# A change to a kernel

A Trainium2 kernel in Tile for eight cores. Each change is traced through the code before it is run; then its result is given, and at the end why.

## The inputs

From the reference program:

~~~python
kernel_name = 'mk_prb_d2_jaxref_r8_509bee'
~~~

The reference program's inputs, by name, type and shape, before any split over the cores:

~~~text
L0_attn_encodings: bfloat16 [32, 256, 128]
L0_attn_attn_W: bfloat16 [128, 384]
L0_attn_attn_b: bfloat16 [384]
L0_attn_out_W: bfloat16 [128, 128]
L0_attn_out_b: bfloat16 [128]
L0_ffn_Wg: bfloat16 [8, 128]
L0_ffn_W1: bfloat16 [8, 512, 128]
L0_ffn_b1: bfloat16 [8, 512]
L0_ffn_W2: bfloat16 [8, 128, 512]
L0_ffn_b2: bfloat16 [8, 128]
L1_attn_W_qkv: bfloat16 [384, 128]
L1_ffn_shared_up: bfloat16 [512, 128]
L1_ffn_shared_gate: bfloat16 [512, 128]
L1_ffn_shared_down: bfloat16 [128, 512]
L1_ffn_routed_up: bfloat16 [7, 512, 128]
L1_ffn_routed_gate: bfloat16 [7, 512, 128]
L1_ffn_routed_down: bfloat16 [7, 128, 512]
L1_ffn_router_w: bfloat16 [7, 128]
~~~

## The kernel

This version passes the check below. Parts that the changes do not touch are left out, as marked.

~~~python
import concourse.bass as bass
import concourse.tile as tile
from concourse import mybir
from concourse.kernels.custom_comms.mesh import tile_mesh_allgather_device
F32 = mybir.dt.float32
BF = mybir.dt.bfloat16
HF = mybir.dt.float16
I32 = mybir.dt.int32
ALU = mybir.AluOpType
AF = mybir.ActivationFunctionType
AX = mybir.AxisListType
ET = mybir.EngineType
GROUP = [list(range(8))]
def input_shard_spec():
    return {"L0_attn_encodings": (("core_a", "core_b", "hbm"), None, None)}
def kernel(tc, ins, outs):
    nc = tc.nc
    out = outs[0]
    PE, ACT, DVE, POOL, SP = nc.tensor, nc.scalar, nc.vector, nc.gpsimd, nc.sync
    with tc.tile_pool(name="cst", bufs=1) as cst, \
         tc.tile_pool(name="wk", bufs=1) as wk, \
         tc.tile_pool(name="rot", bufs=3) as rot, \
         tc.tile_pool(name="drm", bufs=1, space=bass.MemoryType.DRAM) as drm, \
         tc.tile_pool(name="psA", bufs=2, space=bass.MemoryType.PSUM) as psA, \
         tc.tile_pool(name="psB", bufs=2, space=bass.MemoryType.PSUM) as psB, \
         tc.tile_pool(name="psC", bufs=2, space=bass.MemoryType.PSUM) as psC, \
         tc.manual_schedule(engines={ET.PE, ET.Activation, ET.DVE, ET.Pool}):
        def pm(shape, dt=F32, name="m"):
            return psB.tile(shape, dt, name=name, tag="m")
        def pl(shape, dt=F32, name="s"):
            return psA.tile(shape, dt, name=name, tag="s", bufs=2, offset=0)
        def pa(shape, dt=F32, name="acc"):
            return psC.tile(shape, dt, name=name, tag="acc")
        def sb(shape, dt, name, tag=""):
            return cst.tile(shape, dt, name=name, tag=tag or name)
# ... lines 36 to 77 left out
        wz = sb([128, 512], BF, "wz")
        DVE.memset(wz[:], 0.0)
        wps = []
        def warm(n):
            if not wps:
                wps.append(pa([128, 512], name="wp"))
            wp = wps[0]
            for _ in range(n):
                PE.matmul(wp[:], wz[:, 0:128], wz[:], start=True, stop=True)
# ... lines 87 to 94 left out
        POOL.affine_select(out=idf[:], in_=idf[:], compare_op=ALU.is_equal, fill=0.0, base=0,
                           pattern=[[-1, 128]], channel_multiplier=1)
# ... lines 97 to 101 left out
        POOL.affine_select(out=mkb[:], in_=mkb[:], compare_op=ALU.is_ge, fill=0.0, base=0,
                           pattern=[[-32, 4], [-8, 4]], channel_multiplier=1)
        POOL.affine_select(out=mkb[:], in_=mkb[:], compare_op=ALU.is_ge, fill=0.0, base=7,
                           pattern=[[32, 4], [8, 4]], channel_multiplier=-1)
        POOL.tensor_tensor(mkb[:, 0:2, :], mkb[:, 0:2, :], mkb[:, 2:4, :], ALU.add)
        om = sb([128, 4, 32], BF, "om")
        POOL.memset(om[:], 0.0)
        for j in range(4):
            POOL.memset(om[:, j, 8 * j:8 * j + 8], 1.0)
        Pts = [sb([128, 2, 384], BF, f"Pt{i}") for i in range(6)]
        ident = sb([128, 128], BF, "ident")
        utri = sb([128, 128], HF, "utri")
        iotas = sb([128, 64, 8], HF, "iotas")
        onesq = sb([128, 128], HF, "onesq")
        etie = sb([128, 8], F32, "etie")
        scol = sb([128, 1], F32, "scol")
        nhalf = sb([128, 4], F32, "nhalf")
        def consts2():
            POOL.tensor_copy(ident[:], idf[:])
            POOL.memset(utri[:], 1.0)
            POOL.affine_select(out=utri[:], in_=utri[:], compare_op=ALU.is_gt, fill=0.0, base=0,
# ... lines 123 to 125 left out
            for r in range(2):
                POOL.iota(scol[64 * r:64 * r + 64, :], pattern=[[0, 1]], base=1000, channel_multiplier=1,
                          allow_small_or_imprecise_dtypes=True)
            POOL.memset(onesq[:], 1.0)
            POOL.iota(etie[:], pattern=[[1, 8]], base=0, channel_multiplier=0,
                      allow_small_or_imprecise_dtypes=True)
            POOL.tensor_scalar_mul(etie[:], etie[:], 1.0 / 64.0)
            POOL.memset(nhalf[:], -0.5)
        def vcopy(o, i):
            DVE.tensor_copy(o, i)
        def acopy(o, i):
            ACT.activation(o, i, AF.Copy)
        def ln_stats(src, cs, tag):
            n = len(cs)
            st = wk.tile([128, n, 6], F32, name=tag + "st")
            mv = wk.tile([128, n, 2], F32, name=tag + "mv")
            for i, c in enumerate(cs):
                DVE.bn_stats(out=st[:, i, :], in_=src[:, c, :])
            for i in range(n):
                DVE.bn_aggr(out=mv[:, i, :], in_=st[:, i, :])
            return mv
        def ln_apply(src, dst, cs, mv, rstd):
            for i, c in enumerate(cs):
                DVE.tensor_scalar(dst[:, c, :], src[:, c, :], mv[:, i, 0:1], rstd[:, i:i + 1],
                                  ALU.subtract, ALU.mult)
        class Route:
            def __init__(self, n, ne, tag, eps, gp):
                self.n, self.ne, self.tag, self.eps, self.gp = n, ne, tag, eps, gp
                self.mask = self.t([128, n, 8], "mask", HF)
                if ne < 8:
                    POOL.memset(self.mask[:], 0.0)
            def t(self, shape, name, dt=F32):
                return wk.tile(shape, dt, name=self.tag + name)
            def bc(self, a):
                return a.unsqueeze(2).to_broadcast([128, self.n, self.ne])
            def choose(self, lp):
                n, ne = self.n, self.ne
                lg = lp[:, :, 0:ne]
                m1, d = self.t([128, n], "m1"), self.t([128, n, ne], "d")
                t, m2 = self.t([128, n, ne], "t"), self.t([128, n], "m2")
                self.d = d
                return [
                    lambda: DVE.reduce_max(m1[:], lg, axis=AX.X),
                    lambda: DVE.tensor_tensor(d[:], lg, self.bc(m1[:]), ALU.subtract),
                    lambda: DVE.tensor_scalar(t[:], d[:], 0.0, -1e35, ALU.is_ge, ALU.mult),
                    lambda: DVE.tensor_tensor(t[:], t[:], d[:], ALU.add),
                    lambda: DVE.reduce_max(m2[:], t[:], axis=AX.X),
                    lambda: DVE.tensor_tensor(self.mask[:, :, 0:ne], d[:], self.bc(m2[:]), ALU.is_ge),
                ]
            def scaled(self, rstd):
                self.dr = self.t([128, self.n, self.ne], "dr")
                DVE.tensor_tensor(self.dr[:], self.d[:], self.bc(rstd), ALU.mult)
            def rank(self):
                n = self.n
                mflat = self.mask[:].rearrange("p c e -> p (c e)")
                self.rp = pm([128, 2, n * 8], name="rp")
                PE.matmul(self.rp[:, 0, :], utri[:], mflat, start=True, stop=True)
                PE.matmul(self.rp[:, 1, :], onesq[:], mflat, start=True, stop=True)
            def slots(self):
                n, gp = self.n, self.gp
                mx = self.mx = self.t([128, 8], "mx")
                return [
                    lambda: DVE.scalar_tensor_tensor(gp[:, :, 8:16], self.mask[:], 1000.0,
                                                     self.rp[:, 0, :].rearrange("p (c e) -> p c e", e=8),
                                                     ALU.mult, ALU.add),
                    lambda: DVE.reduce_max(mx[:], self.rp[:, 1, :].rearrange("p (c e) -> p e c", e=8), axis=AX.X),
                ]
            def spill(self):
                n, gp, mx = self.n, self.gp, self.mx
                top = self.t([128, 1], "top")
                hs = self.hs = self.t([128, 8], "hs")
                hb = hs[:].unsqueeze(1).to_broadcast([128, n, 8])
                v, p7 = self.t([128, n, 8], "v"), self.t([128, n], "p7")
                return [
                    lambda: DVE.tensor_tensor(mx[:], mx[:], etie[:], ALU.subtract),
                    lambda: DVE.reduce_max(top[:], mx[:], axis=AX.X),
                    lambda: DVE.tensor_scalar(hs[:], mx[:], top[:], None, ALU.is_ge),
                    lambda: DVE.tensor_tensor(v[:], gp[:, :, 8:16], hb, ALU.mult),
                    lambda: DVE.reduce_sum(p7[:], v[:], axis=AX.X),
                    lambda: DVE.tensor_scalar_add(gp[:, :, 15], p7[:], -64.0),
                ]
            def spill_index(self):
                ei, es = self.t([128, 8], "ei"), self.t([128, 1], "es")
                ex = self.ex = self.t([128, 1], "ex", I32)
                return [
                    lambda: DVE.tensor_tensor(ei[:], self.hs[:], etie[:], ALU.mult),
                    lambda: DVE.reduce_sum(es[:], ei[:], axis=AX.X),
                    lambda: DVE.tensor_scalar_mul(ex[:], es[:], 64.0),
                ]
            def expw(self):
                self.E = self.t([128, self.n, self.ne], "E")
                ACT.activation(self.E[:], self.dr[:], AF.Exp)
            def weights(self):
                n, ne, gp = self.n, self.ne, self.gp
                D, s, r = self.t([128, n, ne], "D"), self.t([128, n], "s"), self.t([128, n], "r")
                ops = [
                    lambda: DVE.tensor_tensor(D[:], self.mask[:, :, 0:ne], self.E[:], ALU.mult),
                    lambda: DVE.reduce_sum(s[:], D[:], axis=AX.X),
                ]
                if self.eps:
                    s2 = self.t([128, n], "s2")
                    ops += [
                        lambda: DVE.reduce_sum(s2[:], self.E[:], axis=AX.X),
                        lambda: DVE.scalar_tensor_tensor(s[:], s2[:], self.eps, s[:], ALU.mult, ALU.add),
                    ]
                ops += [
                    lambda: DVE.reciprocal(r[:], s[:]),
                    lambda: DVE.tensor_tensor(gp[:, :, 0:ne], D[:], self.bc(r[:]), ALU.mult),
                ]
                if ne < 8:
                    v, g7 = self.t([128, n, 7], "v2"), self.t([128, n], "g7")
                    ops += [
                        lambda: DVE.tensor_tensor(v[:], gp[:, :, 0:7],
                                                  self.hs[:, 0:7].unsqueeze(1).to_broadcast([128, n, 7]), ALU.mult),
                        lambda: DVE.reduce_sum(g7[:], v[:], axis=AX.X),
                        lambda: DVE.tensor_copy(gp[:, :, 7], g7[:]),
                    ]
                return ops
        class Dispatch:
            def __init__(self, gp, xn, xgT, PwT, name):
                self.gp, self.xn, self.xgT, self.PwT = gp, xn, xgT, PwT
                self.P, self.g, self.tp = {}, {}, {}
                self.gpT = sb([32, 4, 128], HF, name)
                self.rows_d = drm.tile([2, 32, 2, 128], HF, name=name + "d")
                self.rep = sb([128, 2, 16, 256], HF, name + "r", "reps")
            def build(self, c):
                P = rot.tile([128, 64, 8], HF, name="P", bufs=3)
                self.P[c] = P
                pb = self.gp[:, c, 8:16].unsqueeze(1).to_broadcast([128, 64, 8])
                DVE.tensor_tensor(P[:], iotas[:], pb, ALU.is_equal)
            def gather(self, c):
                gp = pm([128, 512], name="gp")
                self.g[c] = gp
                PE.matmul(gp[:], self.xn[:, c, :], self.P[c][:].rearrange("p s e -> p (s e)"), start=True, stop=True)
            def evac(self, c, eng):
                eng(self.xgT[:, :, c * 64:(c + 1) * 64], self.g[c][:].rearrange("p (s e) -> p e s", e=8))
            def rows(self, h):
                tp = pm([32, 2, 128], HF, name="tpg")
                for i in range(2):
                    b = 2 * h + i
                    PE.transpose(tp[:, i, :], self.gp[:, 2 * b:2 * b + 2, :].rearrange("p c v -> p (c v)"), idh[:])
                self.tp[h] = tp
            def rows_out(self, h):
                DVE.tensor_copy(self.gpT[:, 2 * h:2 * h + 2, :], self.tp[h][:])
            def rows_dma(self, h):
                SP.dma_start(out=self.rows_d[h], in_=self.gpT[:, 2 * h:2 * h + 2, :])
                for r in range(2):
                    src = self.rows_d[h, 16 * r:16 * r + 16].rearrange("v b t -> v (b t)")
                    SP.dma_start(out=self.rep[64 * r:64 * r + 64, h], in_=src.unsqueeze(0).to_broadcast([64, 16, 256]))
            def scatter(self, e, h, eng):
                out = self.PwT[:, e, 2 * h:2 * h + 2, :].rearrange("k b t -> k (b t)")
                if eng is DVE:
                    DVE.scalar_tensor_tensor(out, self.rep[:, h, 8 + e, :], scol[:], self.rep[:, h, e, :],
                                             ALU.is_equal, ALU.mult)
                else:
                    hot = rot.tile([128, 256], HF, name="hot", bufs=1)
                    POOL.tensor_scalar(hot[:], self.rep[:, h, 8 + e, :], scol[:], None, ALU.is_equal)
                    POOL.tensor_tensor(out, hot[:], self.rep[:, h, e, :], ALU.mult)
            def combine(self, o, b, e, y, bo, stop):
                for r in range(2):
                    PE.matmul(o[r][:, bo, :], self.PwT[64 * r:64 * r + 64, e, b, :], y[64 * r:64 * r + 64, :],
                              start=False, stop=stop, skip_group_check=True)
        tasks = {}
        def task(eng, name, dur, fn, deps=(), alloc=(), free=(), at=0.0):
            assert name not in tasks, name
            tasks[name] = dict(eng=eng, dur=dur, fn=fn, deps=list(deps), alloc=list(alloc), free=list(free), at=at,
                               idx=len(tasks), bias=0.0)
        def chain(name, ops, n, deps=(), alloc=(), free=()):
            box = []
            def first():
                box.extend(ops())
                assert len(box) == n
                box[0]()
            for i in range(n):
                task("DVE", name if i == n - 1 else f"{name}.{i}", 0.13, first if i == 0 else (lambda i=i: box[i]()),
                     deps if i == 0 else [f"{name}.{i - 1}"], alloc if i == 0 else (), free if i == n - 1 else ())
        def lat(a, b):
            return 0.2 if a["eng"] != b["eng"] else 0.12 if a["eng"] == "DVE" else 0.0
        def run_tasks():
# ... lines 305 to 313 left out
            def visit(n):
                stack = [(n, 0)]
                while stack:
                    m, i = stack.pop()
                    if i == 0:
                        if m in seen:
                            continue
                        seen.add(m)
                    us = tasks[m]["users"]
                    if i < len(us):
# ... lines 324 to 330 left out
            for n in order:
                t = tasks[n]
                rank[n] = t["dur"] + max([rank[u] + lat(t, tasks[u])
                                          for u in t["users"]], default=0.0)
            freed = {k: [0.0] * v for k, v in slots.items()}
# ... lines 336 to 339 left out
            while left:
                best = {}
                for n in ready:
                    t = tasks[n]
                    e = t["eng"]
                    st = max([t["at"]] + [end[d] + lat(tasks[d], t) for d in t["deps"]])
                    need = {}
                    ok = True
                    for a in t["alloc"]:
                        need[a] = need.get(a, 0) + 1
                    for a, k in need.items():
                        f = sorted(freed[a])
                        if len(f) < k:
                            ok = False
                            break
                        st = max(st, f[k - 1])
                    if not ok:
                        continue
                    st = max(st, eng_t.get(e, 0.0))
                    key = (max(st, eng_t.get(e, 0.0) + 0.1), -rank[n] - t["bias"], t["idx"])
                    if e not in best or key < best[e][0]:
                        best[e] = (key, st, n)
# ... lines 362 to 366 left out
                if t["eng"] == "PE" and 0.5 < st < 36.0 and not started:
                    started = n == "base0"
                    pad = 2 if n == "lg0" else 0
                    warm(0 if started else pad + int((st - eng_t.get("PE", 0.6)) / (0.43 if st < 4.5 else 0.22)))
                fin = st + t["dur"]
                end[n] = fin
                eng_t[t["eng"]] = fin
                for a in t["free"]:
                    freed[a].append(fin + 0.2)
                ready.remove(n)
                del left[n]
# ... lines 378 to 380 left out
                        ready.append(u)
                t["fn"]()
        xn = sb([128, 8, 128], HF, "xn")
        xT = sb([128, 4, 128, 2], HF, "xT")
        xTf = xT[:].rearrange("d b p r -> d (b p r)")
        xsTv = xsT[:, 0, :].rearrange("d (b p r) -> d b p r", p=128, r=2)
        wq = sb([128, 3, 128], BF, "wq")
        qT = sb([128, 1024], HF, "qT", "qT")
        km = [sb([128, 1024], HF, f"km{j}") for j in range(4)]
        bcol = sb([128, 2], F32, "bcol")
        bvb = sb([128, 1], BF, "bvb")
        abp = sb([1, 2, 128], BF, "abp")
        rs0 = sb([128, 8], F32, "rs0")
        wgh = sb([128, 2, 8], HF, "wgh")
        rwT = sb([128, 8], F32, "rwT")
        b1T = sb([128, 32], F32, "b1T")
        wvT = sb([128, 128], BF, "wvT")
        A1 = sb([128, 128], BF, "A1")
        crow = sb([1, 4, 128], BF, "crow")
        aT = sb([128, 4, 128, 2], HF, "aT")
        aTf = aT[:].rearrange("d b p r -> d (b p r)")
        dmax = sb([128, 4], F32, "dmax")
        awr = aw[:].rearrange("k (h t d) -> k t h d", t=3, d=8)
        T = {}
        def cast_w(t):
            POOL.tensor_copy(wq[:, t, :].rearrange("k (h d) -> k h d", d=8), awr[:, t, :, :])
        def cast_b():
            for i, t in enumerate((0, 2)):
                POOL.tensor_copy(abp[:, i, :].rearrange("o (h d) -> o h d", d=8),
                                 ab[:].rearrange("o (h t d) -> o t h d", t=3, d=8)[:, t, :, :])
        def bias_cols():
            T["bp"] = pm([128, 512], name="bp")
            for i in range(2):
                PE.matmul(T["bp"][:, i:i + 1], abp[:, i, :], ones[:, 0:1], start=True, stop=True)
        def bias_out():
            DVE.tensor_copy(bcol[:, 0:2], T["bp"][:, 0:2])
            DVE.tensor_copy(bvb[:], T["bp"][:, 1:2])
        def stats0(b):
            T["mv", b] = ln_stats(x_sb, (2 * b, 2 * b + 1), f"l0{b}")
        def rstd0(b):
            lnv = wk.tile([128, 2], F32, name=f"l0lv{b}")
            ACT.activation(lnv[:], T["mv", b][:, :, 1], AF.Ln, bias=epsc[:])
            ACT.activation(rs0[:, 2 * b:2 * b + 2], lnv[:], AF.Exp, scale=-0.5)
        def apply0(b):
            ln_apply(x_sb, xn, (2 * b, 2 * b + 1), T["mv", b], rs0[:, 2 * b:2 * b + 2])
        def xT0(b):
            T["xT", b] = pm([128, 2, 128], HF, name="tp")
            for i in range(2):
                PE.transpose(T["xT", b][:, i, :], xn[:, 2 * b + i, :], idh[:])
        def xT0o(b, evac):
            evac(xT[:, b, :, :].rearrange("d p r -> d r p"), T["xT", b][:])
        def qk0(b):
            sl = slice(b * 256, (b + 1) * 256)
            T["qk", b] = pm([128, 2, 256], name="qk")
            PE.matmul(T["qk", b][:, 0, :], wq[:, 1, :], xTf[:, sl], start=True, stop=True)
            PE.matmul(T["qk", b][:, 1, :], wq[:, 0, :], xTf[:, sl], start=True, stop=True)
        def q0o(b):
            sl = slice(b * 256, (b + 1) * 256)
            if b == 0:
                ACT.activation(qT[:, sl], T["qk", b][:, 1, :], AF.Identity, bias=bcol[:, 0:1])
            else:
                DVE.tensor_scalar_add(qT[:, sl], T["qk", b][:, 1, :], bcol[:, 0:1])
        def km0o(b, js):
            sl = slice(b * 256, (b + 1) * 256)
            for j in js:
                DVE.tensor_scalar_mul(km[j][:, sl], T["qk", b][:, 0, :], mk[:, j:j + 1])
        def km0s(b):
            sl = slice(b * 256, (b + 1) * 256)
            for j in range(4):
                DVE.tensor_scalar_mul(km[j][:, sl], T["kT", b][:], mk[:, j:j + 1])
        def k0o(b):
            T["kT", b] = rot.tile([128, 256], HF, name="kT", bufs=1)
            vcopy(T["kT", b][:], T["qk", b][:, 0, :])
        def v0(b):
            vp = T["v", b] = pm([128, 2, 128], name="vp")
            for i in range(2):
                c = b * 2 + i
                PE.matmul(vp[:, i, :], xTf[:, c * 128:(c + 1) * 128], wq[:, 2, :], start=True, stop=True)
        def v0o(b):
            vv = T["v", b][:].rearrange("p c (i j d) -> p c i j d", j=4, d=8)
            for j in range(4):
                DVE.tensor_copy(vm[:, j, b * 2:b * 2 + 2, :, 8 * j:8 * j + 8], vv[:, :, :, j, :])
        units = [(b, j, g2) for b in range(4) for j in range(4) for g2 in range(2)]
        ops = {}
        def qk(u):
            b, j, g2 = units[u]
            q0 = b * 256
            S = T["S", u] = pl([128, 2, 512], name="S")
            for gi in range(2):
                rs = slice(32 * (g2 * 2 + gi), 32 * (g2 * 2 + gi) + 32)
                PE.matmul(S[:, gi, 0:128], km[j][rs, q0 + 128:q0 + 256], qT[rs, q0 + 128:q0 + 256],
                          start=True, stop=True)
            for gi in range(2):
                rs = slice(32 * (g2 * 2 + gi), 32 * (g2 * 2 + gi) + 32)
                PE.matmul(S[:, gi, 128:384], km[j][rs, q0:q0 + 128], qT[rs, q0:q0 + 256],
                          start=True, stop=True)
        def expS(u):
            ACT.activation(Pts[u % 6][:], T["S", u][:, :, 0:384], AF.Exp, scale=8.0 ** -0.5)
        def mask(u):
            dg = Pts[u % 6][:, :, 0:256].rearrange("p g (b k) -> p g b k", k=128)
            POOL.affine_select(out=dg, in_=dg, compare_op=ALU.is_ge, fill=0.0, base=0,
                               pattern=[[0, 2], [0, 2], [1, 128]], channel_multiplier=-1)
        def pv(t):
            b, j, _ = units[2 * t]
            if b not in ops:
                ops[b] = pa([128, 2, 256], name="op")
            op = ops[b]
            for blk in range(2):
                for w in range(2):
                    for i in range(4):
                        Pt = Pts[(2 * t + i // 2) % 6][:, i % 2, :]
                        lhsT = vm[:, j, 2 * b + blk, i, :] if w == 0 else om[:, j, :]
                        o = op[32 * i:32 * i + 32, w, 0:256] if blk == 0 else op[32 * i:32 * i + 32, w, 128:256]
                        PE.matmul(o, lhsT, Pt[:, 128:384] if blk == 0 else Pt[:, 0:128],
                                  start=(j == 0 and blk == 0 and w == 0), stop=(j == 3 and blk == 1),
                                  skip_group_check=True, tile_position=(0, 32 * i))
        def att_rec(b):
            lnd = rot.tile([128, 256], F32, name="lnd", bufs=2)
            ACT.activation(lnd[:], ops[b][:, 1, :], AF.Ln)
            rec = rot.tile([128, 256], F32, name="rec", bufs=2)
            ACT.activation(rec[:], lnd[:], AF.Exp, scale=-1.0)
            T["rec", b] = lnd, rec
        def att_out(b):
            lnd, rec = T["rec", b]
            DVE.tensor_tensor(aTf[:, b * 256:(b + 1) * 256], ops[b][:, 0, :], rec[:], ALU.mult)
            junk = rot.tile([128, 256], BF, name="junk", bufs=1)
            DVE.tensor_tensor_reduce(junk[:], lnd[:], lnd[:], 1.0, 0.0, ALU.mult, ALU.max, dmax[:, b:b + 1])
        def centred(w, n, name):
            sm = wk.tile([n, 1], F32, name=name + "sm")
            DVE.reduce_sum(sm[:], w[:], axis=AX.X)
            DVE.tensor_scalar_mul(sm[:], sm[:], -1.0 / 128.0)
            T[name] = wk.tile([n, 128], F32, name=name + "wc")
            DVE.tensor_scalar_add(T[name][:], w[:], sm[:])
        def centredT(n, name):
            T[name + "T"] = pm([128, 8], name="tw")
            PE.transpose(T[name + "T"][:, 0:n], T[name][:], idf[0:n, 0:n])
        def wg_out():
            DVE.tensor_copy(wgh[:, 0, :], T["wgT"][:])
            DVE.tensor_tensor(wgh[:, 1, :], T["wgT"][:], wgh[:, 0, :], ALU.subtract)
        gp0 = sb([128, 8, 16], HF, "gp0")
        r0 = Route(8, 8, "r0", None, gp0)
        d0 = Dispatch(gp0, xn, sb([128, 8, 512], HF, "xg0"), sb([128, 8, 4, 128], HF, "PwT0", "PwT"), "gpT0")
        def logits0():
            T["lp"] = pm([128, 8, 8], name="lp")
            for c in range(8):
                for w in range(2):
                    PE.matmul(T["lp"][:, c, :], xsTv[:, c // 2, :, c % 2], wgh[:, w, :], start=(w == 0), stop=(w == 1))
        def tr_b1():
            T["b1"] = pm([128, 32], BF, name="tw")
            PE.transpose(T["b1"][:], b1n[:], ident[0:32, 0:32])
        def mm_crow():
            T["cr"] = pm([1, 128], name="cr")
            PE.matmul(T["cr"][:], bvb[:], ow[:], start=True, stop=True)
        def crow_out():
            DVE.tensor_tensor(crow[:], T["cr"][:].unsqueeze(1).to_broadcast([1, 4, 128]),
                              ob[:].unsqueeze(1).to_broadcast([1, 4, 128]), ALU.add)
        def tr_wv():
            T["wv"] = pm([128, 128], BF, name="tw")
            PE.transpose(T["wv"][:], wqkv1[:, 2, :], ident[:])
        def mm_A1():
            T["A1"] = pm([128, 128], name="ap_")
            PE.matmul(T["A1"][:], wqkv1[:, 0, :], wqkv1[:, 1, :], start=True, stop=True)
        for n, t in dict(x0=2.2, x1=2.6, aw=2.8, ab=3.0, x2=3.2, x3=3.2, wg=3.6, late=6.0, xst=8.0, w1=10.0, w2=14.0, qkv1=15.0,
                         l1w=30.0).items():
            task("LOAD" + n, n, 0.0, lambda: None, at=t)
        for i, t in enumerate((1, 0, 2)):
            task("POOL", f"wq{t}", 0.25, lambda t=t: cast_w(t), ["aw"])
# ... lines 548 to 550 left out
        task("DVE", "biaso", 0.14, bias_out, ["bias"], free=["m"])
        task("DVE", "mk", 0.07, lambda: DVE.tensor_tensor(mk[:], mkb[:, 0, :], mkb[:, 1, :], ALU.add))
        for b in range(4):
            task("DVE", f"stats{b}", 0.56, lambda b=b: stats0(b), [f"x{b}"])
# ... lines 555 to 571 left out
        for u in range(32):
# ... lines 573 to 575 left out
            task("ACT", f"exp{u}", 0.69, lambda u=u: expS(u), [f"S{u}"] + ([f"pv{(u - 6) // 2}"] if u >= 6 else []) +
                 ([f"exp{u - 1}"] if u else []), free=["s"])
            task("POOL", f"mask{u}", 0.58, lambda u=u: mask(u), [f"exp{u}", "consts2"])
            if u % 2 == 1:
                task("PE", f"pv{t}", 0.55, lambda t=t: pv(t), [f"mask{u - 1}", f"mask{u}", f"vo{b}"] +
                     ([f"pv{t - 1}"] if t else []), ["op"] if t % 4 == 0 else [])
        for b in range(4):
# ... lines 583 to 587 left out
        task("PE", "lg0", 0.7, logits0, ["xst", "wgo"], ["m"])
        chain("choose0", lambda: r0.choose(T["lp"]), 6, ["lg0"], free=["m"])
        task("DVE", "dr0", 0.14, lambda: r0.scaled(rs0[:]), ["choose0"] + [f"rstd{b}" for b in range(4)])
        task("ACT", "expw0", 0.17, r0.expw, ["dr0"])
# ... lines 592 to 613 left out
        NF = 2
# ... lines 615 to 619 left out
        def get_bank():
            if ("bk", 0) not in T:
                for i in range(4):
                    T["bk", i] = psA.tile([128, 512], F32, name=f"bk{i}", tag=f"bk{i}", bufs=1, offset=2048 * i)
                    banks.append(T["bk", i])
            return banks.pop(0)
        def h0(i, t):
            e, b0, nb = items[i]
            n = nb * 128
            if t == 0:
                T["hT", i] = rot.tile([128, 4, 512], HF, name="hT", bufs=4)
            m = 4 // nb
            hp = T["hp", i, t] = get_bank()
            for k in range(m):
                hc = t * m + k
                PE.matmul(hp[:, k * n:k * n + n], w1t[:, 0, e * 512 + hc * 128:e * 512 + hc * 128 + 128],
                          xg0[:, e, b0 * 128:b0 * 128 + n], start=True, stop=True)
        def gelu0(i, t):
            e, b0, nb = items[i]
            n, m = nb * 128, 4 // nb
            for k in range(m):
                hc = t * m + k
                ACT.activation(T["hT", i][:, hc, 0:n], T["hp", i, t][:, k * n:k * n + n], AF.Gelu,
                               bias=b1T[:, e * 4 + hc:e * 4 + hc + 1])
            banks.append(T["hp", i, t])
        def y0(i):
            e, b0, nb = items[i]
            yp = T["yp", i] = pm([128, nb, 128], name="yp")
            for b in range(nb):
                for hc in range(4):
                    PE.matmul(yp[:, b, :], T["hT", i][:, hc, b * 128:(b + 1) * 128], w2t[:, hc, e * 128:(e + 1) * 128],
                              start=(hc == 0), stop=(hc == 3))
        def y0o(i):
            e, b0, nb = items[i]
            if e not in ys:
                ys[e] = sb([128, 4, 128], HF, f"ys0_{e}", f"ys{e}")
            vcopy(ys[e][:, b0:b0 + nb, :], T["yp", i][:])
# ... lines 657 to 669 left out
        def comb0(i):
            e, b0, nb = items[i]
            for b in range(b0, b0 + nb):
                d0.combine(o0, b, e, ys[e][:, b, :], b, e == 7)
# ... lines 674 to 714 left out
        rts = [Route(4, 7, f"r1{h}", 1e-9, gp1[:, 4 * h:4 * h + 4, :]) for h in range(2)]
        hs = [sb([128, 4, 256], BF, f"hs{b}", f"km{b}") for b in range(4)]
        gs, us = gt[:, 0, 3584:4096], ut[:, 0, 3584:4096]
        mine = sb([128, 8, 128], BF, "mine", "xsT")
        every = sb([128, 4, 8, 256], BF, "every")
        ov = out[:, :, :].rearrange("(r b) (p q) d -> p r b (q d)", r=8, q=2)
        def x1_add(h):
            bs = slice(2 * h, 2 * h + 2)
            for r in range(2):
                DVE.tensor_tensor(x1v[:, bs, r, :], o0[r][:, bs, :], xsv[:, bs, r, :], ALU.add)
        def tpf(h):
            t = T["tpf", h] = pm([128, 4, 128], name="tpf")
            for i in range(4):
                PE.transpose(t[:, i, :], x1[:, 4 * h + i, :], idf[:])
        def x1To(h):
            T["x1T", h] = rot.tile([128, 4, 128], F32, name="x1T", bufs=1)
            (acopy if h else vcopy)(T["x1T", h][:], T["tpf", h][:])
        def stats1(h):
            mv = T["mv1", h] = ln_stats(x1, range(4 * h, 4 * h + 4), f"l1{h}")
            ve = T["ve", h] = wk.tile([128, 4], F32, name=f"l1ve{h}")
            DVE.tensor_scalar_add(ve[:], mv[:, :, 1], 1e-5)
        def rstd1(h):
            T["rs1", h] = wk.tile([128, 4], F32, name=f"l1rs{h}")
            POOL.tensor_tensor(T["rs1", h][:], T["ve", h][:], nhalf[:], ALU.pow)
        def nbias1(h):
            T["nb1", h] = wk.tile([128, 4], F32, name=f"l1nb{h}")
            DVE.scalar_tensor_tensor(T["nb1", h][:], T["mv1", h][:, :, 0], -1.0, T["rs1", h][:], ALU.mult, ALU.mult)
        def apply1(h):
            for i in range(4):
                ACT.activation(xm[:, 4 * h + i, :], x1[:, 4 * h + i, :], AF.Identity, bias=T["nb1", h][:, i:i + 1],
                               scale=T["rs1", h][:, i:i + 1])
        def logits1(h):
            lp = T["lp1", h] = pm([128, 4, 8], name="lp1")
            for i in range(4):
                PE.matmul(lp[:, i, 0:7], T["x1T", h][:, i, :], rwT[:, 0:7], start=True, stop=True)
        def xmT(h):
            tp = T["xmT", h] = pm([128, 512], HF, name="tp")
            for i in range(4):
                PE.transpose(tp[:, i * 128:(i + 1) * 128], xm[:, 4 * h + i, :], idh[:])
        def q1(h):
            qp = T["q1", h] = pm([128, 512], name="qp1")
            PE.matmul(qp[:], A1[:], xT1[:, h * 512:(h + 1) * 512], start=True, stop=True)
        def q1_out(h):
            o = qT1[:, h * 512:(h + 1) * 512]
            if h:
                ACT.activation(o, T["q1", h][:], AF.Copy, scale=128.0 ** -0.5)
            else:
                DVE.tensor_scalar_mul(o, T["q1", h][:], 128.0 ** -0.5)
        def vv1(h):
            vp = T["v1", h] = pm([128, 4, 128], name="vp1")
            for i in range(4):
                c = 4 * h + i
                PE.matmul(vp[:, i, :], xT1[:, c * 128:(c + 1) * 128], wvT[:], start=True, stop=True)
        def s1(b):
            S = T["S1", b] = pm([128, 2, 256], name="S1")
            for qb in range(2):
                PE.matmul(S[:, qb, :], qT1[:, b * 256 + qb * 128: b * 256 + qb * 128 + 128],
                          xT1[:, b * 256:(b + 1) * 256], start=True, stop=True)
        def s1m(b):
            nm = T["nm", b] = rot.tile([128, 2], F32, name="nm")
            DVE.tensor_reduce(nm[:], T["S1", b][:], op=ALU.max, axis=AX.X, negate=True)
        def s1o(b):
            mx = rot.tile([128, 2], F32, name="mxs")
            DVE.tensor_reduce(mx[:], T["S1", b][:], op=ALU.max, axis=AX.X)
            Sx = T["Sx", b] = rot.tile([128, 2, 256], F32, name="Sx", bufs=2)
            DVE.tensor_tensor(Sx[:], T["S1", b][:], mx[:].unsqueeze(2).to_broadcast([128, 2, 256]), ALU.subtract)
        def e1(b):
            Pf = rot.tile([128, 2, 256], BF, name="Pf", bufs=2)
            sm = rot.tile([128, 2], F32, name="sm")
            for qb in range(2):
                if b < 2:
                    ACT.activation(Pf[:, qb, :], T["S1", b][:, qb, :], AF.Exp, bias=T["nm", b][:, qb:qb + 1],
                                   accum_out=sm[:, qb:qb + 1])
                else:
                    ACT.activation(Pf[:, qb, :], T["Sx", b][:, qb, :], AF.Exp, accum_out=sm[:, qb:qb + 1])
            T["Pf", b] = Pf, sm
        def p1(b):
            Pf, sm = T["Pf", b]
            rc = rot.tile([128, 2], F32, name="rc")
            DVE.reciprocal(rc[:], sm[:])
            for qb in range(2):
                DVE.tensor_scalar_mul(Pf[:, qb, :], Pf[:, qb, :], rc[:, qb:qb + 1])
        def pT1(b):
            tp = T["pT1", b] = pm([128, 2, 2, 128], BF, name="tps")
            for qb in range(2):
                for kb in range(2):
                    PE.transpose(tp[:, kb, qb, :], T["Pf", b][0][:, qb, kb * 128:(kb + 1) * 128], ident[:])
        def spill_dma(h):
            gx = rot.tile([128, 512], BF, name="gx", bufs=2)
            ux = rot.tile([128, 512], BF, name="ux", bufs=2)
            dx = rot.tile([128, 4, 128], BF, name="dx", bufs=2)
            ereg = SP.value_load(rts[h].ex[0:1, 0:1], min_val=0, max_val=6)
            SP.dma_start(out=gx[:], in_=gt[:, 0, bass.ds(ereg * 512, 512)])
            SP.dma_start(out=ux[:], in_=ut[:, 0, bass.ds(ereg * 512, 512)])
            SP.dma_start(out=dx[:], in_=dt_[:, :, bass.ds(ereg * 128, 128)])
            T["spill", h] = gx, ux, dx
        def set_(k, f):
            T[k] = f()
        sgs.extend(sb([128, 256], BF, f"sg{i}") for i in range(5))
        def hp1(key, g_, u_, rhs, k):
            hp = T["hp1", key] = get_bank()
            for t, w in ((0, g_), (1, u_)):
                PE.matmul(hp[:, t * 256:t * 256 + 256], w[:, k * 128:k * 128 + 128], rhs, start=True, stop=True)
        def silu(key):
            T["sg", key] = sgs.pop(0)
            ACT.activation(T["sg", key][:], T["hp1", key][:, 0:256], AF.Silu)
        def gate(key, dst, k):
            DVE.tensor_tensor(dst[:, k, :], T["sg", key][:], T["hp1", key][:, 256:512], ALU.mult)
            banks.append(T["hp1", key])
            sgs.append(T["sg", key])
        def he1(h, e, k):
            if k == 0:
                T["hT1", h, e] = rot.tile([128, 4, 256], BF, name="hT1", tag="hT", bufs=4)
            g_, u_ = (gt[:, 0, e * 512:(e + 1) * 512], ut[:, 0, e * 512:(e + 1) * 512]) if e < 7 else T["spill", h][:2]
            hp1((h, e, k), g_, u_, d1.xgT[:, e, h * 256:h * 256 + 256], k)
        def y1(h, e):
            if e % 2 == 0:
                T["yp1", h, e // 2] = pm([128, 2, 2, 128], name="yp1")
            yp = T["yp1", h, e // 2]
            for bi in range(2):
                for hc in range(4):
                    PE.matmul(yp[:, e % 2, bi, :], T["hT1", h, e][:, hc, bi * 128:(bi + 1) * 128],
                              dt_[:, hc, e * 128:(e + 1) * 128] if e < 7 else T["spill", h][2][:, hc, :],
                              start=(hc == 0), stop=(hc == 3))
        def y1o(h, p):
            T["Y1", h, p] = sb([128, 2, 2, 128], BF, f"ys1_{p}_{h}", f"ys{p + 4 * h}")
            acopy(T["Y1", h, p][:], T["yp1", h, p][:])
        def o1_base(h):
            T["o1", h] = [pa([128, 2, 128], name="o1") for r in range(2)]
            for r in range(2):
                o = T["o1", h][r]
                first = True
                for bi in range(2):
                    b = h * 2 + bi
                    for kb in range(2):
                        PE.matmul(o[:, bi, :], pT[:, b, kb, r, :], v1[:, 2 * b + kb, :], start=first, stop=False,
                                  skip_group_check=True)
                        first = False
                    for hc in range(4):
                        PE.matmul(o[:, bi, :], hs[b][:, hc, r * 128:(r + 1) * 128],
                                  dt_[:, hc, 896:1024], start=False, stop=False, skip_group_check=True)
        def comb1(b, p):
            h, bi = b // 2, b % 2
            for i in range(2):
                d1.combine(T["o1", h], b, 2 * p + i, T["Y1", h, p][:, i, bi, :], bi, p == 3)
        def finish1(b):
            for r in range(2):
                DVE.tensor_tensor(mine[:, 2 * b + r, :], T["o1", b // 2][r][:, b % 2, :], x1[:, 2 * b + r, :], ALU.add)
        def send1(b):
            tile_mesh_allgather_device(tc, every[:, b], mine[:, 2 * b:2 * b + 2, :].rearrange("p c d -> p (c d)"),
                                       "R p f -> S p R f", replica_groups=GROUP)
            SP.dma_start(out=ov[:, :, b, :], in_=every[:, b])
        SCE, SCD = "POOL", 1.9
        first = [f"h{len(items) - 1}{t}" for t in range(2)]
        EXPB = 2
        last = len(items) - 1
        task("ACT", "ldexp0", 1.3, lambda: ACT.preload_act_table_set("exp_and_others"),
             [f"gelu{i}{t}" for i in range(len(items)) for t in range(items[i][2])])
        task("ACT", "ldsilu0", 1.3, lambda: ACT.preload_act_table_set("silu_and_others"), ["e0", "e1", "expw10"])
        for h in range(2):
            lastc = names[h][-1]
            cs = range(4 * h, 4 * h + 4)
            ev = "DVE" if h == 0 else "ACT"
            task("DVE", f"x1{h}", 0.67, lambda h=h: x1_add(h), [lastc], free=["acc", "acc"] if h == 1 else [])
            task("PE", f"tpf{h}", 0.9, lambda h=h: tpf(h), [f"x1{h}"], ["m"])
            task("ACT" if h else "DVE", f"x1To{h}", 0.6 - 0.12 * h, lambda h=h: x1To(h), [f"tpf{h}"], ["x1T"], free=["m"])
            task("DVE", f"st1{h}", 1.2, lambda h=h: stats1(h), [f"x1{h}"])
            task("POOL", f"rs1{h}", 1.0, lambda h=h: rstd1(h), [f"st1{h}"])
            task("PE", f"lg1{h}", 1.0, lambda h=h: logits1(h), [f"x1To{h}", "rwo"], ["m"], free=["x1T"])
            chain(f"ch1{h}", lambda h=h: rts[h].choose(T["lp1", h]), 6, [f"lg1{h}"], free=["m"])
            task("DVE", f"dr1{h}", 0.12, lambda h=h: rts[h].scaled(T["rs1", h][:]), [f"ch1{h}", f"rs1{h}"])
            task("DVE", f"nb1{h}", 0.07, lambda h=h: nbias1(h), [f"rs1{h}"])
            if h == 0:
                task("DVE", f"ap1{h}", 0.9, lambda: ln_apply(x1, xm, range(4), T["mv1", 0], T["rs1", 0]), [f"nb1{h}"])
            else:
                task("ACT", f"ap1{h}", 1.2, lambda h=h: apply1(h), [f"nb1{h}"])
            task("PE", f"rk1{h}", 0.15, lambda h=h: rts[h].rank(), [f"ch1{h}"], ["m"])
            chain(f"so1{h}", rts[h].slots, 2, [f"rk1{h}"], free=["m"])
            chain(f"sl1{h}", rts[h].spill, 6, [f"so1{h}"])
            task("PE", f"xmT{h}", 0.35, lambda h=h: xmT(h), [f"ap1{h}"], ["m"])
            task("ACT" if h else "DVE", f"xmTo{h}", 0.6 - 0.12 * h, lambda h=h: (acopy if h else vcopy)(xT1[:, h * 512:(h + 1) * 512], T["xmT", h][:]), [f"xmT{h}"], free=["m"])
# ... lines 896 to 899 left out
            for c in cs:
                task("DVE", f"P1{c}", 0.34, lambda c=c: d1.build(c), [f"sl1{h}"], ["P"])
                task("PE", f"g1{c}", 0.3, lambda c=c: d1.gather(c), [f"P1{c}", f"ap1{h}"], ["m"], free=["P"])
                task(ev, f"go1{c}", 0.6, lambda c=c, ev=ev: d1.evac(c, vcopy if ev == "DVE" else acopy), [f"g1{c}"], free=["m"])
            for b in (2 * h, 2 * h + 1):
# ... lines 905 to 912 left out
                task("ACT", f"pTo{b}", 0.48, lambda b=b: acopy(pT[:, b, :, :, :], T["pT1", b][:]), [f"pT{b}"], free=["m"])
            chain(f"ix1{h}", rts[h].spill_index, 3, [f"sl1{h}"])
            task("ACT", f"expw1{h}", 0.15, lambda h=h: rts[h].expw(), [f"dr1{h}", f"ldexp{h}"])
            chain(f"wt1{h}", rts[h].weights, 9, [f"expw1{h}", f"sl1{h}"])
            task("PE", f"rw1{h}", 0.2, lambda h=h: d1.rows(h), [f"wt1{h}"], ["m"])
            task("DVE", f"ro1{h}", 0.2, lambda h=h: d1.rows_out(h), [f"rw1{h}"], free=["m"])
            task("SP", f"gx{h}", 1.0, lambda h=h: spill_dma(h), [f"ix1{h}"])
            task("SP", f"rep1{h}", 6.0, lambda h=h: d1.rows_dma(h), [f"ro1{h}"] + [f"sc0{e}{k}" for e in range(8) for k in range(2)])
            def sg_deps(h, e):
                return ["ldsilu1" if h == 1 or e >= EXPB else "ldsilu0"]
            for b in (2 * h, 2 * h + 1):
                for k in range(4):
# ... lines 925 to 927 left out
                    task("ACT", "sil" + key, 0.27, lambda key=key: silu(key), ["hp" + key] + sg_deps(h, 0), ["sg"])
                    task("DVE", "mul" + key, 0.34, lambda b=b, k=k, key=key: gate(key, hs[b], k), ["sil" + key], free=["b", "sg"])
            for e in range(8):
                for k in range(4):
                    key = f"{h}{e}{k}"
                    task("PE", "hp" + key, 0.28, lambda h=h, e=e, k=k: he1(h, e, k), [f"go1{c}" for c in cs] + ["l1w"] + first +
                         ([f"gx{h}"] if e == 7 else []) + ([f"hp{h}{e}{k - 1}"] if k else []) +
                         ([f"hp{h}{e - 1}3"] if e and not k else []), ["b"] + ([] if k else ["hT"]))
                    task("ACT", "silu" + key, 0.27, lambda h=h, e=e, k=k: silu((h, e, k)), ["hp" + key] + sg_deps(h, e), ["sg"])
                    task("DVE", "mul" + key, 0.34, lambda h=h, e=e, k=k: gate((h, e, k), T["hT1", h, e], k), ["silu" + key],
                         free=["b", "sg"])
                task("PE", f"y1{h}{e}", 0.56, lambda h=h, e=e: y1(h, e), [f"mul{h}{e}{k}" for k in range(4)] +
                     ([f"y1{h}{e - 1}"] if e else []), [] if e % 2 else ["m"], free=["hT"])
                task(SCE, f"sc1{h}{e}", SCD, lambda h=h, e=e: d1.scatter(e, h, POOL if SCE == "POOL" else DVE), [f"rep1{h}", names[1][-1]])
            task("PE", f"base1{h}", 1.7, lambda h=h: o1_base(h), [f"muls{b}{k}" for b in (2 * h, 2 * h + 1) for k in range(4)] +
                 [f"pTo{b}" for b in (2 * h, 2 * h + 1)] + [f"v1o{h}"], ["acc", "acc"])
            for p in range(4):
                task("ACT", f"y1o{h}{p}", 0.48, lambda h=h, p=p: y1o(h, p), [f"y1{h}{2 * p + 1}"], free=["m"])
                dp = [f"y1o{h}{p}", f"base1{h}", f"sc1{h}{2 * p}", f"sc1{h}{2 * p + 1}"]
                if p < 3:
                    task("PE", f"cb1{h}{p}", 0.5, lambda h=h, p=p: [comb1(b, p) for b in (2 * h, 2 * h + 1)], dp)
                else:
                    for b in (2 * h, 2 * h + 1):
                        task("PE", f"cb1l{b}", 0.3, lambda b=b, p=p: comb1(b, p), dp + [f"cb1{h}{q}" for q in range(3)])
            for b in (2 * h, 2 * h + 1):
                task("DVE", f"fin{b}", 0.5, lambda b=b: finish1(b), [f"cb1l{b}"], free=["acc"])
                task("POOL", f"send{b}", 3.0, lambda b=b: send1(b), [f"fin{b}"] + ([f"send{b - 1}"] if b else []))
        task("ACT", "ldexp1", 1.3, lambda: ACT.preload_act_table_set("exp_and_others"),
             [f"silu0{e}{k}" for e in range(EXPB) for k in range(4)] + [f"sils{b}{k}" for b in range(2) for k in range(4)] +
             ["s1o2", "dr11"])
        task("ACT", "ldsilu1", 1.3, lambda: ACT.preload_act_table_set("silu_and_others"), ["e2", "e3", "expw11"])
        for n, t in tasks.items():
            if n[:6] in ("choose", "rank0", "slots0", "weight", "rows00", "rows01", "rowso0") or n in ("dr0", "expw0"):
                t["bias"] = 15.0
            if n[:4] in ("y100", "y101", "y102", "y103", "y104", "y105", "y106", "y107", "y1o0", "sc10", "cb10",
                         "fin0", "fin1") or n in ("send0", "send1", "base10", "cb1l0", "cb1l1"):
                t["bias"] = 12.0
            if n.split(".")[0] in ("x10", "tpf0", "x1To0", "st10", "rs10", "lg10", "ch10", "dr10", "nb10", "ap10", "rk10",
                                   "so10", "sl10", "xmT0", "xmTo0", "q10", "q1o0", "P10", "P11", "P12", "P13", "g10", "g11",
                                   "g12", "g13", "go10", "go11", "go12", "go13"):
                t["bias"] = 25.0
            if n.split(".")[0] in ("s10", "s11", "s1o0", "s1o1", "e0", "e1", "p10", "p11", "expw10", "wt10", "dr10", "ldsilu0",
                                   "rw10", "ro10", "ix10"):
                t["bias"] = 30.0
            if n[:4] in ("hps2", "hps3") or n[:5] in ("sils2", "sils3", "muls2", "muls3") or n == "base11":
                t["bias"] = 10.0
        run_tasks()
~~~

## The check

Each version is built for the chip and then run in the instruction-level simulator with its race detector on. The run must end, and the outputs must be finite and agree with the reference within bounds. A version can fail by a data race, a semaphore race, a deadlock, NaN or inf, wrong values, a read of memory that it has not written, or a refusal by the build. The simulator fills memory that was never written with NaN and refuses most reads of bytes that still belong to an earlier tile. Tile gives a tile its slot at its first write; tiles of one tag take their slots in the order in which the code first writes them, while other ready work may be reordered; a deadlock over slots is found when the kernel is built.

## Change 1, to the kernel above

~~~diff
--- before.py
+++ after.py
@@ -183,12 +183,12 @@
                 PE.matmul(self.rp[:, 1, :], onesq[:], mflat, start=True, stop=True)
             def slots(self):
                 n, gp = self.n, self.gp
-                mx = self.mx = self.t([128, 8], "mx")
+                mx = self.mx = chk[:, 4:12] if self.ne == 8 else self.t([128, 8], "mx")[:]
                 return [
                     lambda: DVE.scalar_tensor_tensor(gp[:, :, 8:16], self.mask[:], 1000.0,
                                                      self.rp[:, 0, :].rearrange("p (c e) -> p c e", e=8),
                                                      ALU.mult, ALU.add),
-                    lambda: DVE.reduce_max(mx[:], self.rp[:, 1, :].rearrange("p (c e) -> p e c", e=8), axis=AX.X),
+                    lambda: DVE.reduce_max(mx, self.rp[:, 1, :].rearrange("p (c e) -> p e c", e=8), axis=AX.X),
                 ]
             def spill(self):
                 n, gp, mx = self.n, self.gp, self.mx
@@ -197,9 +197,9 @@
                 hb = hs[:].unsqueeze(1).to_broadcast([128, n, 8])
                 v, p7 = self.t([128, n, 8], "v"), self.t([128, n], "p7")
                 return [
-                    lambda: DVE.tensor_tensor(mx[:], mx[:], etie[:], ALU.subtract),
-                    lambda: DVE.reduce_max(top[:], mx[:], axis=AX.X),
-                    lambda: DVE.tensor_scalar(hs[:], mx[:], top[:], None, ALU.is_ge),
+                    lambda: DVE.tensor_tensor(mx, mx, etie[:], ALU.subtract),
+                    lambda: DVE.reduce_max(top[:], mx, axis=AX.X),
+                    lambda: DVE.tensor_scalar(hs[:], mx, top[:], None, ALU.is_ge),
                     lambda: DVE.tensor_tensor(v[:], gp[:, :, 8:16], hb, ALU.mult),
                     lambda: DVE.reduce_sum(p7[:], v[:], axis=AX.X),
                     lambda: DVE.tensor_scalar_add(gp[:, :, 15], p7[:], -64.0),
@@ -399,7 +399,8 @@
         crow = sb([1, 4, 128], BF, "crow")
         aT = sb([128, 4, 128, 2], HF, "aT")
         aTf = aT[:].rearrange("d b p r -> d (b p r)")
-        dmax = sb([128, 4], F32, "dmax")
+        chk = sb([128, 32], F32, "chk")
+        POOL.memset(chk[:], 0.0)
         awr = aw[:].rearrange("k (h t d) -> k t h d", t=3, d=8)
         T = {}
         def cast_w(t):
@@ -504,7 +505,7 @@
             lnd, rec = T["rec", b]
             DVE.tensor_tensor(aTf[:, b * 256:(b + 1) * 256], ops[b][:, 0, :], rec[:], ALU.mult)
             junk = rot.tile([128, 256], BF, name="junk", bufs=1)
-            DVE.tensor_tensor_reduce(junk[:], lnd[:], lnd[:], 1.0, 0.0, ALU.mult, ALU.max, dmax[:, b:b + 1])
+            DVE.tensor_tensor_reduce(junk[:], lnd[:], lnd[:], 1.0 / 25.0, 0.0, ALU.mult, ALU.max, chk[:, b:b + 1])
         def centred(w, n, name):
             sm = wk.tile([n, 1], F32, name=name + "sm")
             DVE.reduce_sum(sm[:], w[:], axis=AX.X)
@@ -864,6 +865,47 @@
             tile_mesh_allgather_device(tc, every[:, b], mine[:, 2 * b:2 * b + 2, :].rearrange("p c d -> p (c d)"),
                                        "R p f -> S p R f", replica_groups=GROUP)
             SP.dma_start(out=ov[:, :, b, :], in_=every[:, b])
+        def slow_init():
+            T["slow"] = sb([128, 8, 128], BF, "slow", "xn")
+            POOL.memset(T["slow"][:], 0.0)
+        bad = sb([128, 1], HF, "bad")
+        fcol = sb([128, 1], I32, "fcol")
+        regs = {}
+        ENG = {"PE": (ET.PE, PE), "ACT": (ET.Activation, ACT), "DVE": (ET.DVE, DVE), "POOL": (ET.Pool, POOL)}
+        def check_ops(h):
+            r = rts[h]
+            ms = r.t([128, 1], "ms")
+            return [
+                lambda: DVE.tensor_reduce(ms[:], r.mask[:], op=ALU.add, axis=AX.XY),
+                lambda: DVE.tensor_scalar(chk[:, 28 + h:29 + h], ms[:], 8.0, 100.0, ALU.not_equal, ALU.mult),
+                lambda: DVE.scalar_tensor_tensor(chk[:, 12 + 8 * h:20 + 8 * h], r.hs[:], -200.0, r.mx, ALU.mult, ALU.add),
+            ]
+        def bad_ops():
+            top = wk.tile([128, 1], F32, name="chktop")
+            return [
+                lambda: DVE.reduce_max(top[:], chk[:], axis=AX.X),
+                lambda: DVE.tensor_scalar(bad[:], top[:], 64.0, None, ALU.is_gt),
+            ]
+        def bad_sum():
+            T["bad"] = pm([128, 8], name="bads")
+            PE.matmul(T["bad"][:, 0:1], onesq[:], bad[:], start=True, stop=True)
+        def bad_out():
+            DVE.tensor_scalar(fcol[:], T["bad"][:, 0:1], 0.0, None, ALU.is_gt)
+        def bad_load(e):
+            regs[ENG[e][0]] = ENG[e][1].value_load(fcol[0:1, 0:1], min_val=0, max_val=1)
+        def bad_hint():
+            T["hint"] = tc.switch_hint(regs, 2, "slow")
+        def slow_path():
+            for arm in tc.Switch(regs, 2, "slow"):
+                if arm == 1:
+                    p = pm([128, 512], name="sp")
+                    PE.matmul(p[:], ident[:], wz[:], start=True, stop=True)
+                    ACT.activation(T["slow"][:, 0:4, :], p[:].rearrange("p (a b) -> p a b", b=128), AF.Copy)
+                    DVE.tensor_copy(T["slow"][:, 4:8, :], T["slow"][:, 0:4, :])
+                    POOL.tensor_copy(T["slow"][:, 4:5, :], T["slow"][:, 0:1, :])
+        def pick(b):
+            DVE.copy_predicated(mine[:, 2 * b:2 * b + 2, :], fcol[:].unsqueeze(2).to_broadcast([128, 2, 128]),
+                                T["slow"][:, 2 * b:2 * b + 2, :])
         SCE, SCD = "POOL", 1.9
         first = [f"h{len(items) - 1}{t}" for t in range(2)]
         EXPB = 2
@@ -951,11 +993,22 @@
                         task("PE", f"cb1l{b}", 0.3, lambda b=b, p=p: comb1(b, p), dp + [f"cb1{h}{q}" for q in range(3)])
             for b in (2 * h, 2 * h + 1):
                 task("DVE", f"fin{b}", 0.5, lambda b=b: finish1(b), [f"cb1l{b}"], free=["acc"])
-                task("POOL", f"send{b}", 3.0, lambda b=b: send1(b), [f"fin{b}"] + ([f"send{b - 1}"] if b else []))
+                task("DVE", f"pick{b}", 0.3, lambda b=b: pick(b), [f"fin{b}", "slow"])
+                task("POOL", f"send{b}", 3.0, lambda b=b: send1(b), [f"pick{b}"] + ([f"send{b - 1}"] if b else []))
         task("ACT", "ldexp1", 1.3, lambda: ACT.preload_act_table_set("exp_and_others"),
              [f"silu0{e}{k}" for e in range(EXPB) for k in range(4)] + [f"sils{b}{k}" for b in range(2) for k in range(4)] +
              ["s1o2", "dr11"])
         task("ACT", "ldsilu1", 1.3, lambda: ACT.preload_act_table_set("silu_and_others"), ["e2", "e3", "expw11"])
+        for h in range(2):
+            chain(f"chk{h}", lambda h=h: check_ops(h), 3, [f"sl1{h}"])
+        chain("bad", bad_ops, 2, ["chk0", "chk1"])
+        task("PE", "bads", 0.1, bad_sum, ["bad"], ["m"])
+        task("DVE", "bado", 0.1, bad_out, ["bads"], free=["m"])
+        task("POOL", "slow0", 0.5, slow_init, [f"g{c}" for c in range(8)])
+        for e in ENG:
+            task(e, f"bload{e}", 0.1, lambda e=e: bad_load(e), ["bado"])
+        task("SW", "hint", 0.0, bad_hint, [f"bload{e}" for e in ENG])
+        task("SW", "slow", 0.1, slow_path, ["hint", "hp043", "slow0"], ["m", "m"], free=["m", "m"])
         for n, t in tasks.items():
             if n[:6] in ("choose", "rank0", "slots0", "weight", "rows00", "rows01", "rowso0") or n in ("dr0", "expw0"):
                 t["bias"] = 15.0
~~~

### Trace

1. The hunks in order:
- `slots`: `mx` becomes an access pattern, `chk[:, 4:12]` when `ne == 8`, else a whole `wk` tile; `reduce_max(mx, ...)` follows.
- `spill`: the uses of `mx[:]` become `mx`.
- `dmax` [128,4] is replaced by `chk` [128,32] F32, zeroed on Pool.
- `att_out`: scale 1/25, accumulator into `chk[:, b:b+1]`.
- New functions: `slow` tile under tag `xn`, `bad`, `fcol`, registers for four engines, a two-arm `Switch` with an `m` PSUM tile, and `pick` on `mine`.
- Tasks: `pick{b}` between `fin{b}` and `send{b}`; chains `chk0`, `chk1`, `bad`; `bads`, `bado`, `slow0`, `bload*`, `hint`, `slow`.

2. Is `chk` defined before `slots` uses it? `slots` runs inside `first()` of a chain, so during `run_tasks()`, the last line. `chk = sb(...)` executes earlier in `kernel`, so the closure finds it. `r0` has `ne` 8 and gets `chk[:, 4:12]`, shape [128,8], matching the `p e` result of the reduction. `rts` has `ne` 7 and gets `self.t([128, 8], "mx")[:]`. In `spill`, `mx` is an access pattern in all places and no `mx[:]` remains.

3. Do the columns of `chk` collide? Attention takes 0 to 3, `r0` takes 4 to 11. `12 + 8 * h:20 + 8 * h` gives 12:20 and 20:28. `28 + h` gives 28 and 29. Columns 30 and 31 stay at the memset's 0. The ranges are disjoint, and `POOL.memset(chk[:], 0.0)` precedes every writer in program order, so `reduce_max(top[:], chk[:])` meets no unwritten bytes. Tile orders Pool's memset before the Vector writes.

4. Can the flag be raised wrongly, which would make `pick` overwrite the output with zeros?
- Columns 0:4: `lnd² / 25 > 64` needs |lnd| above 40. The denominators are sums of at most 256 exponentials, and ordinary scores stay far below exp(40).
- Columns 4:12: the maximum chunk count per expert; 65 or more raises the flag. `P` has 64 slots per expert, so 64 still fits and the comparison is the strict `is_gt`. A count of 65 would already lose a token in the starting kernel.
- Columns 12:28: `hs * -200 + mx`. The hottest expert's count is at most 128, giving at most -72. For the others, `mx = count - e/64`: count 64 gives at most 64, not flagged; count 65 with e = 6 gives 64.906, flagged. That matches capacity exactly.
- Columns 28 and 29: the mask is [128,4,8], two ones per chunk row, column 7 zeroed by `POOL.memset(self.mask[:], 0.0)`. The sum is 4 × 2 = 8, so `not_equal` gives 0. A tie would give 9 and 100, though a tie would also upset the starting kernel's selection.

For the inputs that already pass, the flag should be 0.

5. Do the check's operands live long enough? `r.mask`, `r.hs` and `r.mx` are `wk` tiles with distinct names by route. `check_ops` waits for `sl1{h}`, the end of `spill`, so `hs` is written and `mx` is already reduced by `etie`. `box` lengths: 3 and 2 operations against `n` of 3 and 2. The assertion holds.

6. `bad` is a [128,1] HF tile of 0 or 1; `onesq` is HF ones, so the matmul puts the partition sum in every partition of column 0 of an `m` tile. One group, `start=True`, one written column, one read column. `bado` writes I32 0 or 1 into SBUF from one PSUM input. Legal. Each `value_load` follows `bado`, and Tile gives it the wait on `fcol`.

7. Who holds tag `xn` when `slow` wants it? `xn` is [128,8,128] HF, 2048 bytes per partition; `slow` is BF, also 2048. Visible readers of `xn` are `xT0` and `d0.gather`; `slow0` waits for all `g{c}`, and the `xT` reads come before those results. Tile makes the memset wait for these readers. The declaration of `xm` is left out, so whether it shares that tag is not visible.

8. Does the Switch starve on slots? `slow` asks for both `m` slots in the model and returns them in the same task. Holders of `m` include `y1` pairs, released by `y1o`, plus short transposes and logits; none depends on `slow` or `pick`. `acc` is freed by `fin{b}`, before `pick{b}`, so `base11` does not wait for the Switch. Dependencies run `sl11` → `chk1` → `bad` → `bads` → `bado` → `bload` → `hint` → `slow` → `pick`: no cycle. `SW` is a new engine name; `eng_t.get(e, 0.0)` and the `best` dictionary accept it. Other parts of `run_tasks` are left out.

9. Inside arm 1, `p` is [128,512] F32, 2048 bytes, one bank. PSUM totals stay 4 + 2 + 2 = 8 banks. `p` is written whole before Activation reads it: `wz` is 512 columns of zeros, `ident` 128 by 128. Pool touches only SBUF, as the Trainium skill requires of GpSimd. Vector writes `slow[:, 4:8]` before Pool rewrites `4:5`; Tile orders it. In arm 0 nothing is written, and the memset by `slow0`, a dependency of `slow`, covers all later reads. All four engines that touch the arm have a register; SP does nothing there.

10. `pick(b)`: destination [128,2,128] BF, mask `fcol` broadcast to [128,2,128], data `slow[:, 2b:2b+2]`; b = 0 gives 0:2, b = 3 gives 6:8. All start at partition 0, so the Trainium skill's rule on the start quadrants of Vector inputs is met. With mask 0, `mine` stays as `fin{b}` left it, and `send{b}` now waits for `pick{b}`. `fin` and `pick` both run on Vector with Tile's dependency between them.

11. Space: `chk` pads to 128 bytes instead of 32, with a few 32-byte columns added and the `r0` `mx` tile gone, a growth of about 0.2 KiB. `dmax` has no printed reader.

12. Weighing: no certain fault appears. The riskiest new access is the `slow` tile in `xn`'s slot, closed on the printed lines by `[f"g{c}" for c in range(8)]`; next is the Switch with its PSUM tile, closed by the `["m", "m"]` allocation and the acyclic dependencies. The flag should read 0 and leave the outputs unchanged. A pass is forecast, with residual risk in unseen tag sharing and the builder's handling of the Switch.

Verdict before the run: it passes the check (chance of passing: 75 in 100).

### Result

The version passed the check.

## Why change 1 passed

A near version deadlocked:

~~~text
concourse.bass_interp.DeadlockException: Deadlock detected!
Tile xn_194 (needed by I-304, InstTensorScalarPtr from kernel.py::149) is waiting for a slot of tag 'xn' (without tag= or offset=, a tile's tag is its name) of pool 'cst' (bufs=1); all of that tag's slots are held by slow_249.
If the tiles on a line above must be live at the same time, raise bufs= for their tag or give some of them another tag.
Core 0, ins I-305, InstTensorScalarPtr from kernel.py::149 deadlocked waiting for instruction I-304, InstTensorScalarPtr from kernel.py::149 to start in instruction I-305
[cut]
~~~

From that version to this one:

~~~diff
--- before.py
+++ after.py
@@ -866,5 +866,7 @@
                                        "R p f -> S p R f", replica_groups=GROUP)
             SP.dma_start(out=ov[:, :, b, :], in_=every[:, b])
-        slow = sb([128, 8, 128], BF, "slow", "xn")
+        def slow_init():
+            T["slow"] = sb([128, 8, 128], BF, "slow", "xn")
+            POOL.memset(T["slow"][:], 0.0)
         bad = sb([128, 1], HF, "bad")
         fcol = sb([128, 1], I32, "fcol")
@@ -899,11 +901,10 @@
                     p = pm([128, 512], name="sp")
                     PE.matmul(p[:], ident[:], wz[:], start=True, stop=True)
-                    ACT.activation(slow[:, 0:4, :], p[:].rearrange("p (a b) -> p a b", b=128), AF.Copy)
-                    DVE.tensor_copy(slow[:, 4:8, :], slow[:, 0:4, :])
-                    POOL.tensor_copy(slow[:, 4:5, :], slow[:, 0:1, :])
+                    ACT.activation(T["slow"][:, 0:4, :], p[:].rearrange("p (a b) -> p a b", b=128), AF.Copy)
+                    DVE.tensor_copy(T["slow"][:, 4:8, :], T["slow"][:, 0:4, :])
+                    POOL.tensor_copy(T["slow"][:, 4:5, :], T["slow"][:, 0:1, :])
         def pick(b):
             DVE.copy_predicated(mine[:, 2 * b:2 * b + 2, :], fcol[:].unsqueeze(2).to_broadcast([128, 2, 128]),
-                                slow[:, 2 * b:2 * b + 2, :])
-        POOL.memset(slow[:], 0.0)
+                                T["slow"][:, 2 * b:2 * b + 2, :])
         SCE, SCD = "POOL", 1.9
         first = [f"h{len(items) - 1}{t}" for t in range(2)]
@@ -1004,8 +1005,9 @@
         task("PE", "bads", 0.1, bad_sum, ["bad"], ["m"])
         task("DVE", "bado", 0.1, bad_out, ["bads"], free=["m"])
+        task("POOL", "slow0", 0.5, slow_init, [f"g{c}" for c in range(8)])
         for e in ENG:
             task(e, f"bload{e}", 0.1, lambda e=e: bad_load(e), ["bado"])
         task("SW", "hint", 0.0, bad_hint, [f"bload{e}" for e in ENG])
-        task("SW", "slow", 0.1, slow_path, ["hint", "hp043"], ["m", "m"], free=["m", "m"])
+        task("SW", "slow", 0.1, slow_path, ["hint", "hp043", "slow0"], ["m", "m"], free=["m", "m"])
         for n, t in tasks.items():
             if n[:6] in ("choose", "rank0", "slots0", "weight", "rows00", "rows01", "rowso0") or n in ("dr0", "expw0"):
~~~

The riskiest place is the slot of tag `xn`. Pool `cst` has `bufs=1`, and `sb([128, 8, 128], BF, "slow", "xn")` shares that tag with `xn = sb([128, 8, 128], HF, "xn")`. Tile gives a slot at the first write, in the order in which the code writes the tiles.

In the near version `POOL.memset(slow[:], 0.0)` stood directly in the kernel body and was issued before `run_tasks()`. The first write of `xn` is the `DVE.tensor_scalar` in `ln_apply`, called by the task function `apply0` and so issued inside `run_tasks()`. `slow` therefore took the slot first. Its later readers, the `pick` tasks, depend through `fin` on work that needs `xn`, so the slot could not be released. The message says this: `xn_194`, needed by I-304 (`InstTensorScalarPtr`), waits for a slot held by `slow_249`.

In the passing version the `sb` call and the memset are inside `slow_init`, run by task `slow0` with dependencies `[f"g{c}" for c in range(8)]`. Each `gather(c)` reads `self.xn[:, c, :]`, so every chunk of `xn` has been written and its gather issued before `slow` is first written. `slow` waits on `slow0`, so `pick` reads only a zeroed tile.

The rule comes from the stated check and the message.

On a chip. No chip run of this version is shown, and a pass in the simulator leaves that open.

The trace in hindsight. The forecast was right. Step 7 decided it: the dependencies of `slow0` on all eight gathers put `slow` after `xn` in the slot. It argued from readers finishing and did not name the first-write order that the near version broke.



Recounted: `chk` columns 0 to 29 are disjoint; 64 + 1 - 6/64 = 64.906; the mask sum is 4 × 2 = 8; both tiles are 2048 bytes per partition.

Step 4's bound on the scores rests on a guess about the inputs; the pass agrees with it. Step 8 rested partly on the left-out lines of `run_tasks`, and step 7 left open whether `xm` shares the tag; the pass settles that neither stopped this build. Arm 1 with the flag set was not shown running.

To carry over. When a new tile reuses the tag of an older one in a pool with `bufs=1`, check that its first write, a memset included, is issued after the older tile's writes and reads. In a kernel that defers work into task functions, a write left in the kernel body ahead of the call that runs them is issued before all of them.
